# A change to a kernel

A Trainium2 kernel in raw Bass. Each change is traced through the code before it is run; then its result is given, and at the end why.

## The inputs

The reference program's inputs, by name, type and shape:

~~~text
x: float32 [64, 128, 128]
adj: float32 [128, 128]
L0_gnn_Wg0: float32 [128, 128]
L0_gnn_bg0: float32 [128]
L0_gnn_Wg1: float32 [128, 128]
L0_gnn_bg1: float32 [128]
L0_gnn_Wih: float32 [4, 512, 128]
L0_gnn_Whh: float32 [4, 512, 128]
L0_gnn_bih: float32 [4, 512]
L0_gnn_bhh: float32 [4, 512]
L1_gnn_W1: float32 [128, 128]
L1_gnn_b1: float32 [128]
L1_gnn_W2: float32 [128, 128]
L1_gnn_b2: float32 [128]
L2_gnn_W: float32 [3, 128, 128]
L2_gnn_bias: float32 [128]
L3_gnn_Wqkv: float32 [128, 384]
L3_gnn_Wo: float32 [128, 128]
~~~

## The kernel

This version passes the check below. Parts that the changes do not touch are left out, as marked.

~~~python
from contextlib import ExitStack
import concourse.bass as bass
from concourse import mybir
# ... lines 4 to 21 stand in the diff
    G = B // GB
    T = B * N
    with ExitStack() as ctx:
        sbuf = lambda name, shape: ctx.enter_context(nc.sbuf_tensor(name, shape, F32))
        sem = lambda name: ctx.enter_context(nc.semaphore(name))
        bank = [ctx.enter_context(nc.psum_tensor(f"bank{i}", [128, 512], F32)) for i in range(8)]
        ident, ones, below, sub = (sbuf(n, [N, N]) for n in
            ("ident", "ones", "below", "sub"))
        iota_f = sbuf("iota_f", [N, N])
        iota_p = sbuf("iota_p", [N, 1])
        half = sbuf("half", [N, GB])
        nhalf = sbuf("nhalf", [N, GB])
        adj_sb, adjT = sbuf("adj_sb", [N, N]), sbuf("adjT", [N, N])
        adj3T = sbuf("adj3T", [N, 3 * N])
        mask = sbuf("mask", [N, N])
        AQ = sbuf("AQ", [N, 2 * N])
        lap, deg_row = sbuf("lap", [N, N]), sbuf("deg_row", [N, N])
        colw = sbuf("colw", [N, 3])
        masks = sbuf("masks", [N, N, 2])
        v_rep = sbuf("v_rep", [N, N])
        hs = sbuf("hs", [N, 24])
        D_rep, E_rep, NE2 = sbuf("D_rep", [N, N]), sbuf("E_rep", [N, N]), sbuf("NE2", [N, N])
# ... lines 44 to 50 stand in the diff
        RFB = sbuf("RFB", [N, 2, N])
        gam, onehot, dxs = sbuf("gam", [N, N]), sbuf("onehot", [N, N]), sbuf("dxs", [N, N])
        zdn, zup, zt = sbuf("zdn", [N, N]), sbuf("zup", [N, N]), sbuf("zt", [N, N])
        es = sbuf("es", [N, 64])
        VT, U, UT = sbuf("VT", [N, N]), sbuf("U", [N, N]), sbuf("UT", [N, N])
# ... lines 56 to 72 left out
        ld_adj, ld_w, ld_lstm = sem("ld_adj"), sem("ld_w"), sem("ld_lstm")
        ld_x = [sem("ld_x0"), sem("ld_x1")]
        wt_done, wt_read, bias_ready = sem("wt_done"), sem("wt_read"), sem("bias_ready")
        setup_done, setup_read = sem("setup_done"), sem("setup_read")
        NA = ("agg", "lin", "lin1", "mix")
        pA, rA = {n: sem("pA_" + n) for n in NA}, {n: sem("rA_" + n) for n in NA}
        gate_done, gate_read, c_mul, c_done, tanh_done, h_done = (sem(n) for n in
            ("gate_done", "gate_read", "c_mul", "c_done", "tanh_done", "h_done"))
        cmp_read = sem("cmp_read")
        waited = sem("waited")
# ... lines 83 to 94 left out
        X2, Y0, Y1, Y2, XT, XM, VV, SC, OUTB = (take() for _ in range(9))
# ... lines 96 to 98 left out
        smax, ssum, srec = ([sbuf(f"{n}{L}", [N, GB]) for L in range(2)] for n in ("smax", "ssum", "srec"))
        NB = ("back", "agg", "lin", "lout", "spec", "split0", "split1", "split2", "mixs", "xT", "qk", "val", "score",
              "attT", "att")
        pB, rB = {n: sem("pB_" + n) for n in NB}, {n: sem("rB_" + n) for n in NB}
        hid_copied, bias3_added, sm_in, sm_max, sm_exp, sm_rec = (sem(n) for n in
            ("hid_copied", "bias3_added", "sm_in", "sm_max", "sm_exp", "sm_rec"))
        LN = [{n: sem(f"ln{i}_{n}") for n in ("in", "stat", "aggr", "ve", "rstd", "out")} for i in range(4)]
        out_stored = [sem("out_stored0"), sem("out_stored1")]
# ... lines 107 to 137 left out
        const_ready = sem("const_ready")
        e_vec, e_ten, e_pool = sem("e_vec"), sem("e_ten"), sem("e_pool")
        S = {n: sem(n) for n in ("hh_step", "sums_done", "norm_done", "pcol_done", "prep_done", "vrep_done")}
        step_sems = range(S["hh_step"].num, S["vrep_done"].num + 1)
        assert len(step_sems) == len(S)
        S.update({n: sem(n) for n in ("col_ready", "ns_ready", "v_ready", "qrep_done", "q_upd")})
        NSTEP, UNROLL = N - 2, 7
        assert NSTEP % UNROLL == 0
        eig_done = sem("eig_done")
        stored = sem("stored")
        S_rq = {n: sem("rq_" + n) for n in ("n2", "rn")}
# ... lines 149 to 155 stand in the diff
        @block.sync
        def _(sp):
            sp.dma_start(adj_sb[:, :], adj).then_inc(ld_adj, 16)
            sp.dma_start(wnat[:, 0:NPG, :], Wih.rearrange("p (g u) i -> u (p g) i", g=4)).then_inc(ld_lstm, 16)
# ... lines 160 to 166 left out
            sp.dma_start(bg0_row[:, :], bg0.unsqueeze(0)).then_inc(ld_w, 16)
            sp.dma_start(bg1_row[:, :], bg1.unsqueeze(0)).then_inc(ld_w, 16)
            sp.dma_start(b1_col[:, :], b1.unsqueeze(1)).then_inc(ld_w, 16)
            sp.dma_start(b2_rep[:, :], b2.unsqueeze(0).broadcast_to([N, N])).then_inc(ld_w, 16)
            sp.dma_start(b3_rep[:, :], b3.unsqueeze(0).broadcast_to([N, N])).then_inc(ld_w, 16)
# ... lines 172 to 186 left out
        def _(act):
# ... lines 188 to 232 left out
            def later(g, spectral, attention, first):
# ... lines 234 to 248 left out
                if attention:
                    for L in range(2):
                        act.wait_ge(sm_max, g + L - 1)
                        for b in range(GB):
                            ins = act.activation(SC[L][:, b, :], SC[L][:, b, :], ACT.Exp, bias=smax[L][:, b:b + 1],
                                                 accum_out=ssum[L][:, b:b + 1])
                        ins.then_inc(sm_exp, 1)
# ... lines 256 to 264 left out
        def _(pool):
            for t in (ident, sub, below, ones):
                pool.memset(t[:, :], 0.0 if t in (ident, sub) else 1.0).then_inc(e_pool, 1)
# ... lines 268 to 286 left out
            pool.tensor_tensor(hs[:, 4:5], hs[:, 3:4], nhalf[:, 0:1], ALU.pow).then_inc(e_pool, 1)
            with pool.Fori(0, NSTEP - UNROLL + 1, UNROLL) as k0:
                for i in range(UNROLL):
                    pool.wait_ge(S["ns_ready"], k0 + i + 1)
                    pool.tensor_tensor(hs[:, 9:10], hs[:, 8:9], half[:, 0:1], ALU.pow).then_inc(S["norm_done"], 1)
            pool.wait_ge(e_vec, 3)
            pool.tensor_tensor(adj3T[:, 0:N], adjT[:, :], ident[:, :], ALU.mult).then_inc(e_pool, 1)
            pool.tensor_tensor(adj3T[:, N:2 * N], adjT[:, :], below[:, :], ALU.mult).then_inc(e_pool, 1)
            pool.wait_ge(e_pool, 10)
            pool.tensor_tensor(adj3T[:, 2 * N:3 * N], adjT[:, :], adj3T[:, 0:N], ALU.subtract).then_inc(e_pool, 1)
# ... lines 297 to 302 left out
            for p, s, nb, nw, ng, u0, n0 in stages:
                n, W = B // nb, nb * nw
                def hidden(g, lane):
# ... lines 306 to 312 left out
                    pool.sem_inc(waited, 1)
                    pool.tensor_tensor(dst, o, tc, ALU.mult).then_inc(h_done, 1)
                def unit(g, first):
                    for lane in range(2):
# ... lines 317 to 319 left out
                        pool.sem_inc(waited, 1)
                        if s == 0:
                            pool.tensor_tensor(c, gi, gg, ALU.mult).then_inc(c_done, 1)
                        else:
# ... lines 324 to 326 left out
                            pool.sem_inc(waited, 1)
                            pool.tensor_tensor(c, gf, c, ALU.mult).then_inc(c_mul, 1)
                            pool.wait_ge(c_mul, m + 2)
                            pool.sem_inc(waited, 1)
# ... lines 331 to 337 left out
            pool.wait_ge(S_rq["n2"], 1)
            pool.tensor_tensor(es[:, 11:12], es[:, 10:11], nhalf[:, 0:1], ALU.pow).then_inc(S_rq["rn"], 1)
            def later(g, spectral, attention, first):
# ... lines 341 to 345 left out
                if spectral:
                    for L in range(2):
                        if first != 1:
                            pool.wait_ge(pB["back"], g + L - 1)
                            pool.sem_inc(waited, 1)
# ... lines 351 to 365 left out
        def _(pe):
            pe.wait_ge(const_ready, 7)
            pe.wait_ge(ld_adj, 16)
            pe.transpose(bank[0][:, 0:N], adj_sb[:, :], ident[:, :]).then_inc(e_ten, 1)
            pe.wait_ge(e_vec, 8)
            pe.matmul(bank[1][:, 0:N], ones[:, :], deg_row[:, :], start=True, stop=True).then_inc(e_ten, 1)
            pe.wait_ge(e_vec, 12)
            pe.transpose(bank[0][:, 0:N], lap[:, :], ident[:, :]).then_inc(e_ten, 1)
# ... lines 374 to 378 left out
            pe.matmul(bank[7][:, 0:N], vwide, AQ[:, N:2 * N], start=True, stop=True).then_inc(S["qrep_done"], 1)
            with pe.Fori(0, NSTEP - UNROLL + 1, UNROLL) as k0:
                for i in range(UNROLL):
# ... lines 382 to 385 left out
                    pe.transpose(bank[4][:, 0:N], vwide, ident[:, :]).then_inc(S["vrep_done"], 1)
                    pe.matmul(bank[5][:, 0:N], vwide, AQ[:, 0:N], start=True, stop=True).then_inc(S["prep_done"], 1)
                    pe.matmul(bank[3][:, 0:1], AQ[:, 0:N], vcol, start=True, stop=True).then_inc(S["pcol_done"], 1)
                    pe.wait_ge(S["q_upd"], t + 1)
                    pe.matmul(bank[7][:, 0:N], vwide, AQ[:, N:2 * N], start=True, stop=True).then_inc(S["qrep_done"], 1)
            pe.wait_ge(e_vec, 18)
            pe.matmul(bank[0][:, 0:N], ones[:, :], gam[:, :], start=True, stop=True)
            pe.matmul(bank[0][:, N:2 * N], ones[:, :], dxs[:, :], start=True, stop=True).then_inc(e_ten, 1)
# ... lines 394 to 407 left out
            pe.matmul(bank[5][:, 0:NPG], b_nat[:, 1, :], ident[0:NPG, 0:NPG], start=False, stop=True).then_inc(setup_done, 1)
            pe.wait_ge(wt_read, 7)
            pe.matmul(bank[6][0:1, 0:N], ones[:, 0:1], adjT[:, :], start=True, stop=True).then_inc(setup_done, 1)
# ... lines 411 to 441 left out
            pe.wait_ge(cmp_ready, 1)
# ... lines 443 to 448 left out
            for q, (p, s, nb, nw, ng, u0, n0) in enumerate(stages):
                n, W = B // nb, nb * nw
                fewer = min(ng, stages[q - 1][4]) if q else ng
                def unit(g, first):
                    for lane in range(2):
# ... lines 454 to 456 left out
                        elif s == 0:
# ... lines 458 to 467 left out
                            pe.wait_ge(h_done, u0 - n + u + 1)
                            for k, gate in enumerate(ORDER[ng]):
                                pe.matmul(out_k[k], WhhT[:, 4 * (p - 1) + gate, :], cells(hprev, p, u, lane),
                                          start=False, stop=True).then_inc(gate_done, 1)
# ... lines 472 to 484 stand in the diff
            def later(g, spectral, attention, first):
                one = lambda L: g + L + 1
                two = lambda L: g + L - 1
                def each(half, name, k, lhsT, rhs, waits):
                    if not (spectral if half == 1 else attention):
                        return
                    for L in range(2):
                        for s in waits:
                            pe.wait_ge(s, (one if half == 1 else two)(L))
                        bk = (bank1 if half == 1 else bank2)(L, k)
                        for b in range(GB):
                            o = bk[:, b * N:(b + 1) * N]
                            if rhs is None:
                                mm = pe.transpose(o, lhsT[L][:, b, :], ident[:, :])
# ... lines 499 to 501 left out
                def whole(half, name, k, lhsT, src, waits):
                    if not (spectral if half == 1 else attention):
                        return
                    for L in range(2):
                        for s in waits:
                            pe.wait_ge(s, (one if half == 1 else two)(L))
# ... lines 508 to 515 left out
                if attention:
                    for L in range(2):
                        pe.wait_ge(rB["split1"], two(L))
                        pe.wait_ge(rB["split2"], two(L))
# ... lines 520 to 530 left out
                whole(1, "spec", 0, UT[:, :], P2, [rB["lout"]])
                each(2, "attT", 0, SC, None, [sm_exp, rB["val"]])
# ... lines 533 to 535 left out
        def _(v):
            n = [0]
            def step(ins):
                n[0] += 1
                ins.then_inc(e_vec, 1)
# ... lines 541 to 549 stand in the diff
            step(v.scalar_tensor_tensor(hs[:, 5:6], hs[:, 0:1], hs[:, 1:2], hs[:, 2:3], ALU.add, ALU.subtract))
            step(v.tensor_scalar(hs[:, 3:4], hs[:, 5:6], TINY, None, ALU.max))
            v.wait_ge(e_pool, 8)
            step(v.scalar_tensor_tensor(hs[:, 6:7], hs[:, 5:6], 0.0, hs[:, 4:5], ALU.is_gt, ALU.mult))
            step(v.tensor_scalar(deg_row[:, :], ident[:, :], hs[:, 6:7], None, ALU.mult))
            step(v.scalar_tensor_tensor(lap[:, :], ident[:, :], hs[:, 5:6], adj_sb[:, :], ALU.mult, ALU.subtract))
            step(v.tensor_scalar(lap[:, :], lap[:, :], hs[:, 6:7], None, ALU.mult))
            v.wait_ge(e_ten, 2)
            step(v.tensor_tensor(lap[:, :], lap[:, :], bank[1][:, 0:N], ALU.mult))
            step(v.tensor_copy(AQ[:, N:2 * N], ident[:, :]))
# ... lines 560 to 565 stand in the diff
            ns4, norm, sgn, negflag, subsgn, abs_a, nsmin, den, ntau, u1, u1t, u2, vAv, a1, s1 = (
                hs[:, i:i + 1] for i in (8, 9, 10, 11, 15, 17, 14, 18, 19, 20, 21, 23, 7, 16, 22))
            mV, mA = hs[:, 0:2], hs[:, 2:4]
# ... lines 569 to 575 left out
            def householder(k, i, c):
                def own(ins):
                    nonlocal c
                    c += 1
                    ins.then_inc(S["hh_step"], 1)
# ... lines 581 to 584 left out
                at_sgn = own(v.tensor_scalar(sgn, alpha, 0.0, 0.5, ALU.is_ge, ALU.subtract))
# ... lines 586 to 608 left out
                at_vav = own(v.scalar_tensor_tensor(zt[:, :], bank[5][:, 0:N], 1.0, v_rep[:, :], ALU.mult, ALU.mult,
                                                    accum_out=vAv))
# ... lines 611 to 619 left out
                if i == UNROLL - 1:
                    v.sem_clear(step_sems)
# ... lines 622 to 628 left out
            v.memset(hs[:, 12:13], 0.0).then_inc(S["q_upd"], 1)
# ... lines 630 to 633 left out
            step(v.tensor_tensor(colw[:, 0:2], masks[:, 0, :], AQ[:, 0:1].broadcast_to([N, 2]), ALU.mult))
            v.sem_inc(S["col_ready"], 1)
            v.sem_inc(S["hh_step"], 1)
            with v.Fori(0, NSTEP - UNROLL + 1, UNROLL) as k0:
# ... lines 638 to 640 left out
                assert c == 1
            step(update_a2())
            update_q(NSTEP)
            v.wait_ge(S["q_upd"], NSTEP + 2)
            step(v.tensor_tensor(gam[:, :], A, ident[:, :], ALU.mult))
            step(v.tensor_tensor(dxs[:, :], A, sub[:, :], ALU.mult))
# ... lines 647 to 787 stand in the diff
            step(v.tensor_scalar(onehot[:, :], E_rep[:, :], 0.0, 2.0, ALU.is_ge, ALU.mult))
            step(v.tensor_scalar(onehot[:, :], onehot[:, :], -1.0, None, ALU.add))
            for q, m in enumerate(cuts):
                v.scalar_tensor_tensor(es[:, 24 + q:25 + q], onehot[:, m - 1:m], zt[:, m:m + 1], zt[:, m - 1:m],
# ... lines 792 to 799 stand in the diff
            step(v.tensor_tensor(es[:, 50:53], es[:, 24:27], es[:, 32:35], ALU.mult))
            step(v.tensor_tensor(es[:, 50:53], es[:, 50:53], es[:, 50:53], ALU.mult))
            v.wait_ge(lam_out, 1)
# ... lines 803 to 806 left out
            def choose(dst, cond, a, b):
                step(v.tensor_tensor(es[:, 58:59], a, b, ALU.subtract))
# ... lines 809 to 813 left out
            choose(e(33), e(48), e(30), e(29))
            choose(e(34), e(55), e(25), e(32))
            choose(e(35), e(56), e(26), e(33))
# ... lines 817 to 828 stand in the diff
                def norm_in(i, L, src):
                    sm = LN[i]
                    v.wait_ge(sm["in"], val(i, L))
                    for b in range(GB):
                        ins = v.bn_stats(stats[L][:, b, :], src[L][:, b, :])
                    ins.then_inc(sm["stat"], 1)
                    v.wait_ge(sm["stat"], val(i, L))
                    v.sem_inc(waited, 1)
                    for b in range(GB):
                        ins = v.bn_aggr(mv[i][L][:, b, :], stats[L][:, b, :])
                    ins.then_inc(sm["aggr"], 1)
                    v.wait_ge(sm["aggr"], val(i, L))
                    v.tensor_scalar(ve[i][L][:, :], mv[i][L][:, :, 1], LN_EPS, None, ALU.add).then_inc(sm["ve"], 1)
                def norm_out(i, src, dst):
                    sm = LN[i]
                    for L in range(2):
                        v.wait_ge(sm["rstd"], val(i, L))
                        for b in range(GB):
                            ins = v.tensor_scalar(dst[L][:, b, :], src[L][:, b, :], mv[i][L][:, b, 0:1],
                                                  rstd[i][L][:, b:b + 1], ALU.subtract, ALU.mult)
                        ins.then_inc(sm["out"], 1)
# ... lines 850 to 865 left out
                if spectral:
                    for L in range(2):
                        v.wait_ge(pB["lout"], val(1, L))
                        v.tensor_tensor(P2[L], byg(bank1(L, 1)), b2_rep[:, :].unsqueeze(1).broadcast_to([N, GB, N]),
                                        ALU.add).then_inc(rB["lout"], 1)
                if attention:
                    for L in range(2):
                        v.wait_ge(pB["score"], val(2, L))
                        v.scalar_tensor_tensor(SC[L], byg(bank2(L, 1)), N ** -0.5,
# ... lines 875 to 881 stand in the diff
                        v.tensor_tensor(X1[L], byg(bank1(L, 0)), X1[L], ALU.add).then_inc(LN[1]["in"], 1)
                        norm_in(1, L, X1)
                if attention:
                    for L in range(2):
                        v.wait_ge(sm_exp, val(2, L))
                        v.reciprocal(srec[L][:, :], ssum[L][:, :]).then_inc(sm_rec, 1)
                    for L in range(2):
                        v.wait_ge(pB["att"], val(2, L))
                        v.wait_ge(sm_rec, val(2, L))
                        for b in range(GB):
                            ins = v.scalar_tensor_tensor(X2[L][:, b, :], bank2(L, 1)[:, b * N:(b + 1) * N],
                                                         srec[L][:, b:b + 1], X2[L][:, b, :], ALU.mult, ALU.add)
                        ins.then_inc(LN[3]["in"], 1)
# ... lines 895 to 924 left out
~~~

## The check

Each version is built for the chip and then run in the instruction-level simulator with its race detector on. The run must end, and the outputs must be finite and agree with the reference within bounds. A version can fail by a data race, a semaphore race, a deadlock, NaN or inf, wrong values, a read of memory that it has not written, or a refusal by the build. The simulator fills memory that was never written with NaN and refuses most reads of bytes that still belong to an earlier tile. The race detector takes semaphore waits and drains, with what follows from them, as order. Queue order serves between TensorE's matmuls and transposes, except in the row-tile case below; on another engine it does not order a compute instruction's write after an earlier compute instruction's read, whatever the distance. It also counts as data races, when nothing orders them, two engines on one PSUM bank and 32-partition quadrant, reads included; two matmuls from different row tiles of one tiling mode into one bank and quadrant; and two Pool instructions in which different Q7 cores both read or both write the same 16 partitions, the cores being counted from each operand's start partition. A wait on an engine's compute instruction covers its earlier compute instructions. Most reads of SBUF or PSUM bytes last written under another tensor's name are refused, padding included.

## Change 1, to the kernel above

~~~diff
--- before.py
+++ after.py
@@ -4,18 +4,22 @@
 F32 = mybir.dt.float32
 ALU = mybir.AluOpType
 ACT = mybir.ActivationFunctionType
-AX = mybir.AxisListType
+AX_ = mybir.AxisListType
 N = 128
 GB = 4
 GW = GB * N
 SKIPS = 4
 PTS = 16
+H = N // 2
+SEG = 8
+REFINE = 2
 SWEEPS = 2
-RQI = 2
 LN_EPS = 1e-5
 NEG = -1e30
 TINY = 1e-30
-GUARD = 1e-20
+E2_MIN = 1e-14
+CLUSTER = 0.25
+GUARD = 1e-24
 EPS_LAPACK = 2.0 ** -24
 def build(nc, x, adj, Wg0, bg0, Wg1, bg1, Wih, Whh, bih, bhh, W1, b1, W2, b2, W3, b3, Wqkv, Wo, out):
     B = x.shape[0]
@@ -44,7 +48,12 @@
         shifts = sbuf("shifts", [N, PTS])
         steps_f = sbuf("steps_f", [N, PTS])
         pivots = sbuf("pivots", [N, N, PTS])
-        recip = sbuf("recip", [N, 2, PTS])
+        polys = sbuf("polys", [N, H // SEG, SEG + 2, 2 * PTS])
+        poly1, rpoly1 = (sbuf(n, [N, N // SEG, SEG + 2, 2]) for n in ("poly1", "rpoly1"))
+        dterm, scl = sbuf("dterm", [N, 2 * PTS]), sbuf("scl", [N, 2 * PTS])
+        eterm, mags = sbuf("eterm", [N, 2, 2 * PTS]), sbuf("mags", [N, 2, 2 * PTS])
+        dx_two, NE2_two = sbuf("dx_two", [N, 2, N]), sbuf("NE2_two", [N, 2, N])
+        Qn, AX, E = sbuf("Qn", [N, N]), sbuf("AX", [N, N]), sbuf("E", [N, N])
         cnt = sbuf("cnt", [N, PTS])
         cmpb = sbuf("cmpb", [N, N, PTS])
         QFB = sbuf("QFB", [N, 2, N])
@@ -149,7 +158,8 @@
         rq_chain, sw_chain = sem("rq_chain"), sem("sw_chain")
         cmp_ready, cmp_summed = sem("cmp_ready"), sem("cmp_summed")
         lam_in, lam_out, vec_signed, vt_ready = sem("lam_in"), sem("lam_out"), sem("vec_signed"), sem("vt_ready")
-        RQ_STEPS = 3 * (N - 1) + 24
+        narrow, vec_ready, rf_in, rf_AU, rf_B, rf_lam, rf_UE, rf_chain = (sem(n) for n in
+            ("narrow", "vec_ready", "rf_in", "rf_AU", "rf_B", "rf_lam", "rf_UE", "rf_chain"))
         block = ctx.enter_context(nc.Block())
         x_g = x.rearrange("b t d -> t b d")
         out_g = out.rearrange("b t d -> t b d")
@@ -472,13 +482,29 @@
                 pairs(pe, n, unit)
                 h_base[p] = u0
             pe.wait_ge(gate_read, NGATES)
+            pe.wait_ge(vec_ready, 1)
+            pe.transpose(bank[3][:, 0:N], zt[:, :], ident[:, :]).then_inc(e_ten, 1)
+            pe.wait_ge(vt_ready, 1)
+            pe.matmul(bank[4][:, 0:N], AQ[:, N:2 * N], VT[:, :], start=True, stop=True)
+            pe.matmul(bank[5][:, 0:N], VT[:, :], AQ[:, N:2 * N], start=True, stop=True)
+            pe.transpose(bank[3][:, N:2 * N], AQ[:, N:2 * N], ident[:, :]).then_inc(e_ten, 1)
+            for r in range(REFINE):
+                pe.wait_ge(rf_in, 4 * r + 1)
+                pe.matmul(bank[4][:, 0:N], lap[:, :], U[:, :], start=True, stop=True)
+                pe.matmul(bank[3][:, 0:N], U[:, :], U[:, :], start=True, stop=True).then_inc(rf_AU, 1)
+                pe.wait_ge(rf_in, 4 * r + 2)
+                pe.matmul(bank[5][:, 0:N], U[:, :], AX[:, :], start=True, stop=True).then_inc(rf_B, 1)
+                pe.wait_ge(rf_in, 4 * r + 3)
+                pe.matmul(bank[6][:, 0:N], ones[:, :], deg_row[:, :], start=True, stop=True).then_inc(rf_lam, 1)
+                pe.wait_ge(rf_in, 4 * r + 4)
+                pe.matmul(bank[4][:, 0:N], UT[:, :], E[:, :], start=True, stop=True)
+                pe.matmul(bank[6][:, 0:N], E[:, :], UT[:, :], start=True, stop=True).then_inc(rf_UE, 1)
+            pe.wait_ge(rf_in, 4 * REFINE + 1)
+            pe.matmul(bank[3][:, 0:N], U[:, :], Qn[:, :], start=True, stop=True).then_inc(e_ten, 1)
             pe.wait_ge(lam_in, 1)
             pe.matmul(bank[2][:, 0:1], ones[:, :], es[:, 20:21], start=True, stop=True).then_inc(lam_out, 1)
             pe.wait_ge(vec_signed, 1)
-            pe.transpose(bank[3][:, 0:N], zt[:, :], ident[:, :]).then_inc(e_ten, 1)
-            pe.wait_ge(vt_ready, 1)
-            pe.matmul(bank[4][:, 0:N], AQ[:, N:2 * N], VT[:, :], start=True, stop=True)
-            pe.matmul(bank[5][:, 0:N], VT[:, :], AQ[:, N:2 * N], start=True, stop=True).then_inc(e_ten, 1)
+            pe.transpose(bank[4][:, 0:N], UT[:, :], ident[:, :]).then_inc(e_ten, 1)
             pe.wait_ge(eig_done, 1)
             pe.wait_ge(e_pool, 13)
             flat = lambda a: a.rearrange("p b n -> p (b n)")
@@ -541,9 +567,9 @@
                 v.wait_ge(e_vec, n[0])
             v.wait_ge(const_ready, 7)
             v.wait_ge(ld_adj, 16)
-            step(v.tensor_reduce(hs[:, 0:1], adj_sb[:, :], AX.X, ALU.add))
+            step(v.tensor_reduce(hs[:, 0:1], adj_sb[:, :], AX_.X, ALU.add))
             v.wait_ge(e_ten, 1)
-            step(v.tensor_reduce(hs[:, 1:2], bank[0][:, 0:N], AX.X, ALU.add))
+            step(v.tensor_reduce(hs[:, 1:2], bank[0][:, 0:N], AX_.X, ALU.add))
             step(v.tensor_copy(adjT[:, :], bank[0][:, 0:N]))
             step(v.scalar_tensor_tensor(lap[:, :], adj_sb[:, :], 1.0, ident[:, :], ALU.mult, ALU.mult,
                                         accum_out=hs[:, 2:3]))
@@ -560,6 +586,7 @@
             v.wait_ge(e_ten, 3)
             step(v.tensor_tensor(AQ[:, 0:N], lap[:, :], bank[0][:, 0:N], ALU.add))
             step(v.tensor_scalar(AQ[:, 0:N], AQ[:, 0:N], 0.5, None, ALU.mult))
+            v.tensor_copy(lap[:, :], AQ[:, 0:N])
             A, QT = AQ[:, 0:N], AQ[:, N:2 * N]
             tail, norm2, alpha = (bank[2][:, i:i + 1] for i in range(3))
             x, vc = colw[:, 1:2], hs[:, 12:13]
@@ -647,141 +674,188 @@
             v.wait_ge(e_ten, 4)
             step(v.tensor_copy(D_rep[:, :], bank[0][:, 0:N]))
             step(v.tensor_copy(E_rep[:, :], bank[0][:, N:2 * N]))
-            step(v.tensor_tensor(NE2[:, :], E_rep[:, :], E_rep[:, :], ALU.mult))
-            step(v.tensor_scalar(NE2[:, :], NE2[:, :], TINY, -1.0, ALU.max, ALU.mult))
             step(v.tensor_scalar(zdn[:, :], E_rep[:, :], -1.0, None, ALU.mult))
             step(v.tensor_tensor(zdn[:, :], zdn[:, :], E_rep[:, :], ALU.max))
             step(v.tensor_copy(zup[:, 0:1], zdn[:, 0:1]))
             step(v.tensor_tensor(zup[:, 1:N], zdn[:, 1:N], zdn[:, 0:N - 1], ALU.add))
             step(v.tensor_tensor(gam[:, :], D_rep[:, :], zup[:, :], ALU.subtract))
             step(v.tensor_tensor(dxs[:, :], D_rep[:, :], zup[:, :], ALU.add))
-            step(v.tensor_reduce(es[:, 0:1], gam[:, :], AX.X, ALU.min))
-            step(v.tensor_reduce(es[:, 1:2], dxs[:, :], AX.X, ALU.max))
+            step(v.tensor_reduce(es[:, 0:1], gam[:, :], AX_.X, ALU.min))
+            step(v.tensor_reduce(es[:, 1:2], dxs[:, :], AX_.X, ALU.max))
             step(v.tensor_scalar(es[:, 0:1], es[:, 0:1], -1e-5, None, ALU.add))
             step(v.tensor_tensor(es[:, 2:3], es[:, 1:2], es[:, 0:1], ALU.subtract))
-            step(v.tensor_scalar(es[:, 2:3], es[:, 2:3], 1e-5, 1.0 / (N * PTS), ALU.add, ALU.mult))
-            step(v.tensor_scalar(es[:, 3:4], iota_p[:, :], float(PTS), es[:, 2:3], ALU.mult, ALU.mult))
-            step(v.tensor_tensor(es[:, 3:4], es[:, 3:4], es[:, 0:1], ALU.add))
-            step(v.tensor_scalar(shifts[:, :], steps_f[:, :], es[:, 2:3], es[:, 3:4], ALU.mult, ALU.add))
-            H = N // 2
-            SWEEP_STEPS = 2 * (H - 1) + 1 + 6
-            def sweep(base):
-                c = [0]
-                def inc(ins):
-                    c[0] += 1
-                    ins.then_inc(sw_chain, 1)
-                def wait():
-                    v.wait_ge(sw_chain, base + c[0])
-                inc(v.tensor_tensor(pivots[:, :, :], D_rep[:, :].unsqueeze(2).broadcast_to([N, N, PTS]),
-                                    shifts[:, :].unsqueeze(1).broadcast_to([N, N, PTS]), ALU.subtract))
-                for i in range(H - 1):
-                    wait()
-                    j = N - 1 - i
-                    inc(v.tensor_scalar(recip[:, :, :], pivots[:, i:j + 1:j - i, :], GUARD, None, ALU.add))
-                    wait()
-                    inc(v.reciprocal(recip[:, :, :], recip[:, :, :]))
-                    wait()
-                    v.scalar_tensor_tensor(pivots[:, i + 1, :], recip[:, 0, :], NE2[:, i:i + 1],
-                                           pivots[:, i + 1, :], ALU.mult, ALU.add)
-                    inc(v.scalar_tensor_tensor(pivots[:, j - 1, :], recip[:, 1, :], NE2[:, j - 1:j],
-                                               pivots[:, j - 1, :], ALU.mult, ALU.add))
-                wait()
-                inc(v.tensor_scalar(recip[:, 0, :], pivots[:, H, :], GUARD, None, ALU.add))
-                wait()
-                inc(v.reciprocal(recip[:, 0, :], recip[:, 0, :]))
-                wait()
-                inc(v.scalar_tensor_tensor(pivots[:, H - 1, :], recip[:, 0, :], NE2[:, H - 1:H],
-                                           pivots[:, H - 1, :], ALU.mult, ALU.add))
-                wait()
-                inc(v.tensor_scalar(pivots[:, :, :], pivots[:, :, :], 0.0, None, ALU.is_lt))
-                wait()
-                inc(v.tensor_reduce(cnt[:, :], pivots[:, :, :].rearrange("p i f -> p f i"), AX.X, ALU.add))
-                wait()
-                return c[0]
-            used = sweep(0)
-            inc_cmp = (v.tensor_tensor(cmpb[:, :, :], cnt[:, :].unsqueeze(1).broadcast_to([N, N, PTS]),
-                                 iota_f[:, :].unsqueeze(2).broadcast_to([N, N, PTS]), ALU.is_le))
-            inc_cmp.then_inc(cmp_ready, 1)
+            step(v.tensor_scalar(es[:, 2:3], es[:, 2:3], 1e-5, None, ALU.add))
+            step(v.reciprocal(es[:, 15:16], es[:, 2:3]))
+            step(v.tensor_scalar(es[:, 15:16], es[:, 15:16], 4.0, None, ALU.mult))
+            step(v.tensor_scalar(D_rep[:, :], D_rep[:, :], es[:, 15:16], None, ALU.mult))
+            step(v.tensor_scalar(E_rep[:, :], E_rep[:, :], es[:, 15:16], None, ALU.mult))
+            step(v.tensor_tensor(es[:, 0:1], es[:, 0:1], es[:, 15:16], ALU.mult))
+            step(v.tensor_tensor(NE2[:, :], E_rep[:, :], E_rep[:, :], ALU.mult))
+            step(v.tensor_scalar(NE2[:, :], NE2[:, :], E2_MIN, -1.0, ALU.max, ALU.mult))
+            step(v.tensor_copy(NE2_two[:, :, :], NE2[:, :].unsqueeze(1).broadcast_to([N, 2, N])))
+            v.memset(es[:, 2:3], 4.0 / (N * PTS))
+            step(v.tensor_scalar(es[:, 3:4], iota_p[:, :], 4.0 / N, es[:, 0:1], ALU.mult, ALU.add))
+            step(v.tensor_scalar(shifts[:, :], steps_f[:, :], 4.0 / (N * PTS), es[:, 3:4], ALU.mult, ALU.add))
+            def dets(link, levels, F, P, dx_pair, ne2_pair):
+                width = 2 * F
+                two = lambda a: a.rearrange("p (d f) -> p d f", d=2)
+                link(v.tensor_copy(two(P[:, 0, 2, :]), dx_pair(0)))
+                at_mag = None
+                for l in range(1, levels):
+                    s_, t = divmod(l, SEG)
+                    cur, prev, nxt = P[:, s_, t + 1, :], P[:, s_, t, :], P[:, s_, t + 2, :]
+                    et = eterm[:, l % 2, 0:width]
+                    if t == 0:
+                        link(v.tensor_tensor(P[:, s_, 0:2, :], P[:, s_ - 1, SEG:SEG + 2, :],
+                                             scl[:, 0:width].unsqueeze(1).broadcast_to([N, 2, width]), ALU.mult))
+                        v.tensor_tensor(two(et), ne2_pair(l), two(prev), ALU.mult)
+                    link(v.tensor_tensor(two(dterm[:, 0:width]), dx_pair(l), two(cur), ALU.mult))
+                    p_next = v.tensor_tensor(nxt, dterm[:, 0:width], et, ALU.add)
+                    if t < SEG - 1 and l < levels - 1:
+                        p_next.then_inc(link.sem, 1)
+                        link.c += 1
+                        v.tensor_tensor(two(eterm[:, (l + 1) % 2, 0:width]), ne2_pair(l + 1), two(cur), ALU.mult)
+                        if t == SEG - 5:
+                            v.scalar_tensor_tensor(mags[:, :, 0:width], P[:, s_, t:t + 2, :], -1.0, P[:, s_, t:t + 2, :],
+                                                   ALU.mult, ALU.max)
+                        elif t == SEG - 4:
+                            v.scalar_tensor_tensor(mags[:, 0, 0:width], mags[:, 0, 0:width], TINY, mags[:, 1, 0:width],
+                                                   ALU.max, ALU.max)
+                        elif t == SEG - 3:
+                            v.reciprocal(scl[:, 0:width], mags[:, 0, 0:width])
+                        v.wait_ge(link.sem, link.c)
+                    else:
+                        link(p_next)
+            class Link:
+                def __init__(self, sem):
+                    self.sem, self.c = sem, 0
+                def __call__(self, ins):
+                    self.c += 1
+                    ins.then_inc(self.sem, 1)
+                    v.wait_ge(self.sem, self.c)
+                def end(self):
+                    v.sem_clear(range(self.sem.num, self.sem.num + 1))
+            def sweep():
+                link = Link(sw_chain)
+                link(v.tensor_tensor(pivots[:, :, :], D_rep[:, :].unsqueeze(2).broadcast_to([N, N, PTS]),
+                                     shifts[:, :].unsqueeze(1).broadcast_to([N, N, PTS]), ALU.subtract))
+                ends = lambda i, j: slice(i, j + 1, j - i)
+                dets(link, H, PTS, polys, lambda l: pivots[:, ends(l, N - 1 - l), :],
+                     lambda l: NE2[:, ends(l - 1, N - 1 - l)].unsqueeze(2).broadcast_to([N, 2, PTS]))
+                last = polys[:, H // SEG - 1, :, :]
+                top, bottom = (lambda l: last[:, SEG + 1 + l - H, 0:PTS]), (lambda l: last[:, SEG + 1 + l - H, PTS:2 * PTS])
+                v.tensor_tensor(mags[:, 0, 0:PTS], top(H), bottom(H), ALU.mult)
+                v.tensor_tensor(mags[:, 0, PTS:2 * PTS], top(H - 1), bottom(H - 1), ALU.mult)
+                v.tensor_tensor(mags[:, 1, 0:PTS], top(H - 1), bottom(H), ALU.mult)
+                link(v.tensor_tensor(cmpb[:, :, :].rearrange("p (s t d) f -> p s t (d f)", t=SEG, d=2),
+                                     polys[:, :, 1:SEG + 1, :], polys[:, :, 2:SEG + 2, :], ALU.mult))
+                link(v.scalar_tensor_tensor(mags[:, 0, 0:PTS], mags[:, 0, PTS:2 * PTS], NE2[:, H - 1:H], mags[:, 0, 0:PTS],
+                                            ALU.mult, ALU.add))
+                link(v.tensor_tensor(cmpb[:, N - 2, :], mags[:, 0, 0:PTS], mags[:, 1, 0:PTS], ALU.mult))
+                link(v.tensor_scalar(cmpb[:, :, :], cmpb[:, :, :], 0.0, None, ALU.is_lt))
+                link(v.tensor_reduce(cnt[:, :], cmpb[:, :, :].rearrange("p i f -> p f i"), AX_.X, ALU.add))
+                return link
+            for P in (polys, poly1):
+                step(v.memset(P[:, 0, 0, :], 0.0))
+                step(v.memset(P[:, 0, 1, :], 1.0))
+            link = sweep()
+            v.tensor_tensor(cmpb[:, :, :], cnt[:, :].unsqueeze(1).broadcast_to([N, N, PTS]),
+                            iota_f[:, :].unsqueeze(2).broadcast_to([N, N, PTS]), ALU.is_le).then_inc(cmp_ready, 1)
+            link.end()
             v.wait_ge(cmp_summed, 1)
             v.scalar_tensor_tensor(es[:, 0:1], bank[1][:, 0:1], es[:, 2:3], es[:, 0:1], ALU.mult, ALU.add)\
                 .then_inc(cmp_read, 1)
             v.wait_ge(cmp_read, 1)
-            with v.Fori(0, SWEEPS) as s:
-                b0 = v.snap(s * (used + 4) + used)
-                v.tensor_scalar(es[:, 2:3], es[:, 2:3], 1.0 / (PTS + 1), None, ALU.mult).then_inc(sw_chain, 1)
-                v.wait_ge(sw_chain, b0 + 1)
-                v.tensor_scalar(shifts[:, :], steps_f[:, :], es[:, 2:3], es[:, 0:1], ALU.mult, ALU.add).then_inc(sw_chain, 1)
-                v.wait_ge(sw_chain, b0 + 2)
-                sweep(b0 + 2)
-                v.tensor_scalar(cnt[:, :], cnt[:, :], iota_p[:, :], None, ALU.is_le, ALU.add, accum_out=es[:, 4:5])\
-                    .then_inc(sw_chain, 1)
-                v.wait_ge(sw_chain, b0 + 3 + used)
-                v.scalar_tensor_tensor(es[:, 0:1], es[:, 4:5], es[:, 2:3], es[:, 0:1], ALU.mult, ALU.add).then_inc(sw_chain, 1)
-                v.wait_ge(sw_chain, b0 + 4 + used)
-            step(v.tensor_tensor(es[:, 7:8], es[:, 0:1], es[:, 2:3], ALU.add))
+            with v.Fori(0, SWEEPS):
+                link = Link(narrow)
+                link(v.tensor_scalar(es[:, 2:3], es[:, 2:3], 1.0 / (PTS + 1), None, ALU.mult))
+                link(v.tensor_scalar(shifts[:, :], steps_f[:, :], es[:, 2:3], es[:, 0:1], ALU.mult, ALU.add))
+                inner = sweep()
+                link(v.tensor_scalar(cnt[:, :], cnt[:, :], iota_p[:, :], None, ALU.is_le, ALU.add, accum_out=es[:, 4:5]))
+                link(v.scalar_tensor_tensor(es[:, 0:1], es[:, 4:5], es[:, 2:3], es[:, 0:1], ALU.mult, ALU.add))
+                inner.end()
+                link.end()
             step(v.scalar_tensor_tensor(es[:, 5:6], es[:, 2:3], 0.5, es[:, 0:1], ALU.mult, ALU.add))
-            step(v.memset(RFB[:, :, :], 0.0))
-            nchain = 1 + 2 * (N - 1) + 1 + 24
-            def twisted(base):
-                c = [0]
-                def link(ins):
-                    c[0] += 1
-                    ins.then_inc(rq_chain, 1)
-                    v.wait_ge(rq_chain, base + c[0])
-                lam = es[:, 5:6]
-                link(v.tensor_scalar(dxs[:, :], D_rep[:, :], lam, None, ALU.subtract))
-                v.tensor_copy(QFB[:, 0, 0:1], dxs[:, 0:1])
-                link(v.tensor_copy(QFB[:, 1, N - 1:N], dxs[:, N - 1:N]))
-                fb = QFB[:, :, :].rearrange("p a b -> p (a b)")
-                rb = RFB[:, :, :].rearrange("p a b -> p (a b)")
-                for i in range(N - 1):
-                    j = N - 1 - i
-                    pair = slice(i, N + j + 1, N + j - i)
-                    link(v.tensor_scalar(rb[:, pair], fb[:, pair], GUARD, None, ALU.add))
-                    link(v.reciprocal(rb[:, pair], rb[:, pair]))
-                    v.tensor_scalar(QFB[:, 0, i + 1:i + 2], RFB[:, 0, i:i + 1], NE2[:, i:i + 1],
-                                    dxs[:, i + 1:i + 2], ALU.mult, ALU.add)
-                    link(v.tensor_scalar(QFB[:, 1, j - 1:j], RFB[:, 1, j:j + 1], NE2[:, j - 1:j],
-                                         dxs[:, j - 1:j], ALU.mult, ALU.add))
-                link(v.tensor_tensor(gam[:, :], QFB[:, 0, :], QFB[:, 1, :], ALU.add))
-                link(v.tensor_tensor(gam[:, :], gam[:, :], dxs[:, :], ALU.subtract))
-                link(v.tensor_scalar(zt[:, :], gam[:, :], -1.0, None, ALU.mult))
-                link(v.tensor_tensor(zt[:, :], gam[:, :], zt[:, :], ALU.max))
-                link(v.tensor_reduce(es[:, 8:9], zt[:, :], AX.X, ALU.min))
-                link(v.tensor_scalar(zt[:, :], zt[:, :], es[:, 8:9], None, ALU.is_le))
-                link(v.tensor_scalar(onehot[:, :], iota_f[:, :], -1.0, float(N), ALU.mult, ALU.add))
-                link(v.tensor_tensor(zt[:, :], zt[:, :], onehot[:, :], ALU.mult))
-                link(v.tensor_reduce(es[:, 9:10], zt[:, :], AX.X, ALU.max))
-                link(v.tensor_scalar(onehot[:, :], onehot[:, :], es[:, 9:10], None, ALU.is_equal))
-                link(v.tensor_tensor(zt[:, :], gam[:, :], onehot[:, :], ALU.mult))
-                link(v.tensor_reduce(es[:, 12:13], zt[:, :], AX.X, ALU.add))
-                link(v.tensor_scalar(RFB[:, :, :], RFB[:, :, :], 1e18, -1e18, ALU.min, ALU.max))
-                v.tensor_copy(zdn[:, 0:1], onehot[:, 0:1])
-                v.scalar_tensor_tensor(gam[:, 1:N], RFB[:, 1, 1:N], -1.0, E_rep[:, 0:N - 1], ALU.mult, ALU.mult)
-                link(v.scalar_tensor_tensor(dxs[:, 0:N - 1], RFB[:, 0, 0:N - 1], -1.0, E_rep[:, 0:N - 1],
-                                            ALU.mult, ALU.mult))
-                v.tensor_tensor_scan(zdn[:, 1:N], gam[:, 1:N], onehot[:, 1:N], zdn[:, 0:1], ALU.mult, ALU.add)
-                link(v.tensor_tensor_scan(zup[:, N - 2::-1], dxs[:, N - 2::-1], onehot[:, N - 2::-1],
-                                          onehot[:, N - 1:N], ALU.mult, ALU.add))
-                link(v.tensor_copy(zup[:, N - 1:N], onehot[:, N - 1:N]))
-                link(v.tensor_tensor(zt[:, :], zdn[:, :], zup[:, :], ALU.add))
-                link(v.tensor_tensor(zt[:, :], zt[:, :], onehot[:, :], ALU.subtract))
-                link(v.scalar_tensor_tensor(gam[:, :], zt[:, :], 1.0, zt[:, :], ALU.mult, ALU.mult,
-                                            accum_out=es[:, 10:11]))
-                return c[0]
-            with v.Fori(0, RQI) as r:
-                b0 = v.snap(r * RQ_STEPS)
-                got = twisted(b0)
-                v.reciprocal(es[:, 14:15], es[:, 10:11]).then_inc(rq_chain, 1)
-                v.wait_ge(rq_chain, b0 + got + 1)
-                v.scalar_tensor_tensor(es[:, 6:7], es[:, 12:13], es[:, 14:15], es[:, 5:6], ALU.mult, ALU.add).then_inc(rq_chain, 1)
-                v.wait_ge(rq_chain, b0 + got + 2)
-                v.tensor_scalar(es[:, 5:6], es[:, 6:7], es[:, 0:1], es[:, 7:8], ALU.max, ALU.min).then_inc(rq_chain, 1)
-                v.wait_ge(rq_chain, b0 + got + 3)
-            assert got + 3 == RQ_STEPS, got
-            v.tensor_copy(es[:, 13:14], es[:, 10:11]).then_inc(S_rq["n2"], 1)
+            link = Link(rq_chain)
+            link(v.tensor_scalar(dx_two[:, :, :], D_rep[:, :].unsqueeze(1).broadcast_to([N, 2, N]), es[:, 5:6], None,
+                                 ALU.subtract))
+            pair = lambda a, i, j: a[:, :, :].rearrange("p a b -> p (a b)")[:, i:N + j + 1:N + j - i].unsqueeze(2)
+            dets(link, N, 1, poly1, lambda l: pair(dx_two, l, N - 1 - l), lambda l: pair(NE2_two, l - 1, N - 1 - l))
+            link(v.tensor_scalar(rpoly1[:, :, 1:SEG + 2, :], poly1[:, :, 1:SEG + 2, :], GUARD, None, ALU.add))
+            link(v.reciprocal(rpoly1[:, :, 1:SEG + 2, :], rpoly1[:, :, 1:SEG + 2, :]))
+            for d in range(2):
+                seg = lambda a: (a[:, d, :] if d == 0 else a[:, d, ::-1]).rearrange("p (s t) -> p s t", t=SEG)
+                v.tensor_tensor(seg(QFB), poly1[:, :, 2:SEG + 2, d], rpoly1[:, :, 1:SEG + 1, d], ALU.mult)
+                ins = v.tensor_tensor(seg(RFB), poly1[:, :, 1:SEG + 1, d], rpoly1[:, :, 2:SEG + 2, d], ALU.mult)
+            link(ins)
+            link(v.tensor_tensor(gam[:, :], QFB[:, 0, :], QFB[:, 1, :], ALU.add))
+            link(v.tensor_tensor(gam[:, :], gam[:, :], dx_two[:, 0, :], ALU.subtract))
+            link(v.scalar_tensor_tensor(zt[:, :], gam[:, :], -1.0, gam[:, :], ALU.mult, ALU.max))
+            link(v.tensor_reduce(es[:, 8:9], zt[:, :], AX_.X, ALU.min))
+            link(v.tensor_scalar(zt[:, :], zt[:, :], es[:, 8:9], None, ALU.is_le))
+            link(v.tensor_scalar(onehot[:, :], iota_f[:, :], -1.0, float(N), ALU.mult, ALU.add))
+            link(v.tensor_tensor(zt[:, :], zt[:, :], onehot[:, :], ALU.mult))
+            link(v.tensor_reduce(es[:, 9:10], zt[:, :], AX_.X, ALU.max))
+            link(v.tensor_scalar(onehot[:, :], onehot[:, :], es[:, 9:10], None, ALU.is_equal))
+            link(v.tensor_scalar(RFB[:, :, :], RFB[:, :, :], 1e15, -1e15, ALU.min, ALU.max))
+            v.tensor_copy(zdn[:, 0:1], onehot[:, 0:1])
+            v.scalar_tensor_tensor(gam[:, 1:N], RFB[:, 1, 1:N], -1.0, E_rep[:, 0:N - 1], ALU.mult, ALU.mult)
+            link(v.scalar_tensor_tensor(dxs[:, 0:N - 1], RFB[:, 0, 0:N - 1], -1.0, E_rep[:, 0:N - 1],
+                                        ALU.mult, ALU.mult))
+            v.tensor_tensor_scan(zdn[:, 1:N], gam[:, 1:N], onehot[:, 1:N], zdn[:, 0:1], ALU.mult, ALU.add)
+            link(v.tensor_tensor_scan(zup[:, N - 2::-1], dxs[:, N - 2::-1], onehot[:, N - 2::-1],
+                                      onehot[:, N - 1:N], ALU.mult, ALU.add))
+            link(v.tensor_copy(zup[:, N - 1:N], onehot[:, N - 1:N]))
+            link(v.tensor_tensor(zt[:, :], zdn[:, :], zup[:, :], ALU.add))
+            link(v.tensor_tensor(zt[:, :], zt[:, :], onehot[:, :], ALU.subtract))
+            v.scalar_tensor_tensor(gam[:, :], zt[:, :], 1.0, zt[:, :], ALU.mult, ALU.mult,
+                                   accum_out=es[:, 10:11]).then_inc(S_rq["n2"], 1)
             v.wait_ge(S_rq["rn"], 1)
-            step(v.tensor_scalar(zt[:, :], zt[:, :], es[:, 11:12], None, ALU.mult))
+            v.tensor_scalar(zt[:, :], zt[:, :], es[:, 11:12], None, ALU.mult).then_inc(vec_ready, 1)
+            v.wait_ge(e_ten, 5)
+            v.tensor_copy(VT[:, :], bank[3][:, 0:N]).then_inc(vt_ready, 1)
+            v.wait_ge(e_ten, 6)
+            v.tensor_copy(U[:, :], bank[4][:, 0:N])
+            v.tensor_copy(Qn[:, :], bank[3][:, N:2 * N])
+            step(v.tensor_copy(UT[:, :], bank[5][:, 0:N]))
+            v.sem_inc(rf_in, 1)
+            lam_col = es[:, 16:17]
+            for r in range(REFINE):
+                v.wait_ge(rf_AU, r + 1)
+                step(v.tensor_copy(AX[:, :], bank[4][:, 0:N]))
+                v.sem_inc(rf_in, 1)
+                v.scalar_tensor_tensor(dxs[:, :], bank[3][:, 0:N], 1.0, ident[:, :], ALU.mult, ALU.mult, accum_out=es[:, 17:18])
+                step(v.scalar_tensor_tensor(gam[:, :], bank[3][:, 0:N], -1.0, ident[:, :], ALU.mult, ALU.add))
+                v.tensor_scalar(gam[:, :], gam[:, :], 0.5, None, ALU.mult)
+                step(v.reciprocal(es[:, 17:18], es[:, 17:18]))
+                v.wait_ge(rf_B, r + 1)
+                step(v.scalar_tensor_tensor(dxs[:, :], bank[5][:, 0:N], 1.0, ident[:, :], ALU.mult, ALU.mult, accum_out=es[:, 18:19]))
+                step(v.tensor_tensor(lam_col, es[:, 18:19], es[:, 17:18], ALU.mult))
+                step(v.tensor_scalar(deg_row[:, :], ident[:, :], lam_col, None, ALU.mult))
+                v.sem_inc(rf_in, 1)
+                v.wait_ge(rf_lam, r + 1)
+                step(v.tensor_copy(dxs[:, :], bank[6][:, 0:N]))
+                v.tensor_tensor(zdn[:, :], bank[3][:, 0:N], dxs[:, :], ALU.mult)
+                step(v.tensor_scalar(zup[:, :], dxs[:, :], lam_col, GUARD, ALU.subtract, ALU.add))
+                v.tensor_tensor(zdn[:, :], bank[5][:, 0:N], zdn[:, :], ALU.subtract)
+                step(v.reciprocal(zup[:, :], zup[:, :]))
+                step(v.tensor_tensor(E[:, :], zdn[:, :], zup[:, :], ALU.mult))
+                v.tensor_scalar(E[:, :], E[:, :], 1.0, -1.0, ALU.min, ALU.max).then_inc(rf_chain, 1)
+                v.wait_ge(rf_chain, 3 * r + 1)
+                step(v.tensor_tensor(zup[:, :], E[:, :], E[:, :], ALU.mult))
+                step(v.tensor_tensor(zup[:, :], zup[:, :], ident[:, :], ALU.add))
+                v.tensor_scalar(zup[:, :], zup[:, :], CLUSTER ** 2, None, ALU.is_le)
+                step(v.tensor_tensor(E[:, :], E[:, :], gam[:, :], ALU.subtract))
+                step(v.tensor_tensor(E[:, :], E[:, :], zup[:, :], ALU.mult))
+                step(v.tensor_tensor(E[:, :], E[:, :], gam[:, :], ALU.add))
+                v.sem_inc(rf_in, 1)
+                v.wait_ge(rf_UE, r + 1)
+                v.tensor_tensor(U[:, :], U[:, :], bank[4][:, 0:N], ALU.add).then_inc(rf_chain, 1)
+                v.tensor_tensor(UT[:, :], UT[:, :], bank[6][:, 0:N], ALU.add).then_inc(rf_chain, 1)
+                v.wait_ge(rf_chain, 3 * r + 3)
+                v.sem_inc(rf_in, 1)
+            v.wait_ge(e_ten, 7)
+            step(v.tensor_copy(zt[:, :], bank[3][:, 0:N]))
             step(v.tensor_scalar(es[:, 19:20], es[:, 5:6], -1.0, None, ALU.mult))
             v.tensor_scalar(es[:, 20:21], es[:, 5:6], ident[:, N - 1:N], None, ALU.mult).then_inc(lam_in, 1)
             cuts = [64, 32, 96, 16, 48, 80, 112]
@@ -792,8 +866,8 @@
                                        ALU.mult, ALU.add)
                 v.tensor_copy(es[:, 32 + q:33 + q], E_rep[:, m - 1:m])
             step(v.tensor_tensor(gam[:, :], zt[:, :], zt[:, :], ALU.mult))
-            step(v.tensor_reduce(es[:, 40:44], gam[:, :].rearrange("p (q i) -> p q i", q=4), AX.X, ALU.add))
-            step(v.tensor_reduce(es[:, 44:46], es[:, 40:44].rearrange("p (q i) -> p q i", q=2), AX.X, ALU.add))
+            step(v.tensor_reduce(es[:, 40:44], gam[:, :].rearrange("p (q i) -> p q i", q=4), AX_.X, ALU.add))
+            step(v.tensor_reduce(es[:, 44:46], es[:, 40:44].rearrange("p (q i) -> p q i", q=2), AX_.X, ALU.add))
             v.tensor_tensor(es[:, 46:47], es[:, 45:46], es[:, 44:45], ALU.is_gt)
             v.tensor_tensor(es[:, 47:48], es[:, 41:42], es[:, 40:41], ALU.is_gt)
             step(v.tensor_tensor(es[:, 48:49], es[:, 43:44], es[:, 42:43], ALU.is_gt))
@@ -817,12 +891,9 @@
             choose(e(36), e(46), e(35), e(34))
             choose(e(37), e(54), e(24), e(36))
             step(v.tensor_scalar(e(37), e(37), -1.0, None, ALU.mult))
-            v.tensor_scalar(zt[:, :], zt[:, :], e(37), None, ALU.mult).then_inc(vec_signed, 1)
-            v.wait_ge(e_ten, 5)
-            v.tensor_copy(VT[:, :], bank[3][:, 0:N]).then_inc(vt_ready, 1)
-            v.wait_ge(e_ten, 6)
-            step(v.tensor_copy(U[:, :], bank[4][:, 0:N]))
-            v.tensor_copy(UT[:, :], bank[5][:, 0:N]).then_inc(eig_done, 1)
+            v.tensor_scalar(UT[:, :], UT[:, :], e(37), None, ALU.mult).then_inc(vec_signed, 1)
+            v.wait_ge(e_ten, 8)
+            v.tensor_copy(U[:, :], bank[4][:, 0:N]).then_inc(eig_done, 1)
             def later(g, spectral, attention, first):
                 def val(i, L):
                     return g + L + 1 if i < 2 else g + L - 1
@@ -875,7 +946,7 @@
                                                mask[:, :].unsqueeze(1).broadcast_to([N, GB, N]),
                                                ALU.mult, ALU.add).then_inc(sm_in, 1)
                         v.wait_ge(sm_in, val(2, L))
-                        v.tensor_reduce(smax[L][:, :], SC[L], AX.X, ALU.max, negate=True).then_inc(sm_max, 1)
+                        v.tensor_reduce(smax[L][:, :], SC[L], AX_.X, ALU.max, negate=True).then_inc(sm_max, 1)
                 if spectral:
                     for L in range(2):
                         v.wait_ge(pB["spec"], val(1, L))
~~~

### Trace

1. The diff, in order.
 - Constants: `AX` becomes `AX_`; `H`, `SEG`=8, `REFINE`=2, `E2_MIN` and `CLUSTER` are new; `GUARD` changes; `RQI` goes.
 - SBUF: `recip` goes; `polys`, `poly1`, `rpoly1`, `dterm`, `scl`, `eterm`, `mags`, `dx_two`, `NE2_two`, `Qn`, `AX`, `E` arrive.
 - Semaphores: `narrow`, `vec_ready`, `rf_in`, `rf_AU`, `rf_B`, `rf_lam`, `rf_UE`, `rf_chain`.
 - TensorE: the transpose of `zt` moves ahead of `lam_in`; a refinement loop uses banks 3 to 6; `e_ten` now reaches 8.
 - VectorE: `lap` gets a copy of A.
 - VectorE: sweeps by `dets` and `Link`, then one twisted pass, then refinement.
 - VectorE tail: `UT` is signed, then transposed into `U`.

2. Names and space. `AX` is now a tensor, so does any `AX.X` remain? The printed reductions all use `AX_.X`. `polys` takes 8·10·32·4 = 10240 bytes per partition, and the total cannot be formed from the printed lines.

3. `v.tensor_copy(lap[:, :], AQ[:, 0:N])` carries no increment. Its source was finished by the preceding `step`, which ends in `v.wait_ge(e_vec, n[0])`. TensorE's last read of the old `lap`, ahead of this copy, precedes `v.wait_ge(e_ten, 3)`. Because the copy is not a `step`, the count that TensorE awaits with `e_vec, 18` is unmoved. Later steps wait on later Vector instructions and cover the copy. Closed.

4. `e_ten` on TensorE: 4 for `gam`/`dxs`, 5 for the `zt` transpose, 6 for the transpose of QT, 7 for `Qn`, 8 for `UT`. VectorE waits for 5, 6, 7, 8 in that order. The two matmuls into banks 4 and 5 ahead of number 6 carry no increment, but the PSUM page of the Trainium skill states that matmuls complete in program order, so the sixth increment covers them. The second bank 3 write follows `vt_ready`, which fires when the VectorE read of bank 3 ends. Closed.

5. Refinement counts. `rf_in` is 1 after the first `UT` copy, then 2, 3, 4, 5 in r=0 and 6, 7, 8, 9 in r=1. TensorE waits for 1, 2, 3, 4, then 5, 6, 7, 8, then 4·2+1 = 9. `rf_chain` is awaited at 1 and 3, then 4 and 6, and three increments occur per round. Every `v.sem_inc` follows a wait, so it does not run ahead of the data.

6. Banks in that loop. Bank 4 is read into `AX` before `rf_in` 2 and rewritten only after 4. Bank 6 is copied to `dxs` before E is formed and rewritten after 4. Banks 3 and 5 are last read in forming `zdn`, before value 4, and rewritten in the next round. Does VectorE meet TensorE in one bank? While `rf_B` fills bank 5, VectorE reads bank 3 only. No collision appears.

7. Diagonal of `zup`: `lam_j - lam_i + GUARD` is about 1e-24, and its reciprocal about 1e24. Times a residual near 1e-7 it stays finite, and the clip to ±1 follows. Then `E*E + ident` exceeds 0.0625 on the diagonal, so `gam` is selected there. Closed for finite inputs.

8. Semaphore clears. `link.end()` clears `sw_chain` after the last `link` waited for its full count, and only VectorE uses it. Inside `Fori`, `inner.end()` and `link.end()` likewise follow waits for the full counts, so each trip starts at 0. In `dets`, the branch with `p_next.then_inc(link.sem, 1)` raises `link.c` and waits for it at the branch's end. Closed.

9. `dets` by hand, first sweep, width 32. `P[:, 0, 0]` is 0 and `P[:, 0, 1]` is 1, both from `step(v.memset(...))`. The first line writes `P[:, 0, 2]` from `dx_pair(0)`. The loop starts at l=1: s_=0, t=1, cur=`P[:,0,2]`, prev=`P[:,0,1]`, nxt=`P[:,0,3]`, et=`eterm[:, 1, 0:32]`. The next line, `if t == 0:`, is false, and `v.tensor_tensor(two(et), ne2_pair(l), two(prev), ALU.mult)` stands inside that block. So l=1 writes `dterm` and then issues `p_next = v.tensor_tensor(nxt, dterm[:, 0:width], et, ALU.add)`.

10. Who wrote `eterm[:, 1]` before that? The other writer is `v.tensor_tensor(two(eterm[:, (l + 1) % 2, 0:width]), ...)`. At l=1 it writes half 0, after `p_next`. It would serve l=1 only from a trip with l=0, and the range begins at 1. Half 1 is first written at l=2, for l=3. The memsets cover `polys` and `poly1` only. `eterm` is a name new in this diff, so the unchanged left-out lines cannot write it. The read at l=1 therefore finds bytes never written under this name.

11. Later trips. At l=2, et is half 0, written at l=1. At l=7, t=7, the `else` branch writes no new eterm; at l=8, t=0, the block fills half 0 from prev after the rescale. At l=63 the branch ends with `link(p_next)`. Only l=1 lacks a writer. `scl` is written at t=5 and first read at l=8; `mags` is written at t=3. In later sweeps and in `poly1`, l=1 would take a stale half 1 left by an earlier call, a wrong value as well.

12. Weighing. Synchronisation, banks and counts close. The unwritten `eterm[:, 1, :]` at l=1 of the first sweep is met on every schedule, ahead of any later consequence, and the simulator holds NaN there. A NaN could also be seen as propagating into `polys`, but the cause and the first event are the read itself. The forecast is a failure by a read of memory never written.

Verdict before the run: it reads memory that it has not written, or goes out of bounds (chance of passing: 3 in 100).

### Result

The version read memory that it had not written, or went out of bounds.

~~~text
RuntimeError: Attempt to read data for sbuf tensor eterm (id: 36) accessed memory that's uninitialized
~~~

## Trying a fix

Steps 9 and 10 found it: the message's `eterm` (id 36, a tensor number) is half 1, read by `p_next` at l=1. The seed product must run at l=1 too, from `prev` = 1.0, without the `scl` rescale that belongs to t=0 alone.

~~~diff
--- before.py
+++ after.py
@@ -709,4 +709,5 @@
                         link(v.tensor_tensor(P[:, s_, 0:2, :], P[:, s_ - 1, SEG:SEG + 2, :],
                                              scl[:, 0:width].unsqueeze(1).broadcast_to([N, 2, width]), ALU.mult))
+                    if t == 0 or l == 1:
                         v.tensor_tensor(two(et), ne2_pair(l), two(prev), ALU.mult)
                     link(v.tensor_tensor(two(dterm[:, 0:width]), dx_pair(l), two(cur), ALU.mult))
~~~

At l=1 the product now fills `eterm` half 1 from slot 1, which the memsets set to 1.0; the following `link` on `dterm` covers that write before `p_next` reads it. Earlier readers of the half were already awaited. No count or space changes. The remaining risk is a later fault hidden so far, in the refinement's values or bounds; the banks and counts there close when retraced. Chance of passing: 84 in 100.

The patched version passed the check.

The run confirms that `eterm` half 1 now has a writer before its first read and that the counts and bounds hold in the simulator; the patched version was not run on a chip. The patch cures the fault, since each call of `dets` gets its seed product. It adds no wait and gives up no part of the change.

## Why change 1 failed

The deciding rule is the check's: memory that was never written may as a rule not be read. Before the change these lines were protected by the first instruction of `sweep`, which filled all of `pivots` before the loop updated it row by row; in `sweep` no term was carried between trips in a buffer of its own. In `twisted`, which `dets` also replaces, two copies filled both ends of `QFB` before the loop read them.

A chip would be harmed, as the code shows: l=1 would add leftover bytes in the first sweep, and in later calls the half that an earlier call left behind. Not run on a chip.

The trace in hindsight. Steps 9 and 10 decided it, by running l=1 by hand. The recount agrees: (1+1)%2 is 0, (2+1)%2 is 1, and the `t == 0` trips of a sweep are l=8, 16 and on to 56, all of which use half 0. Step 11's stale half also holds, since l=62 last writes half 1 for l=63. Step 8's remark that only VectorE uses `sw_chain` rests partly on left-out lines, and step 7's residual near 1e-7 is a guess; neither carries the verdict. The pass of the patched version leaves the counts and bank order of steps 4 to 6 standing in the simulator. No second fault showed.

To carry over. When a loop is rewritten so that each trip computes a term for the next one into a buffer, run the first trip by hand and find who fills the part it reads, especially where the fallback fill runs only at segment starts that the first trip skips.
